# A change to a kernel

A Trainium2 kernel in raw Bass. Each change is traced through the code before it is run; then its result is given, and at the end why.

## The inputs

From the reference program:

~~~python
kernel_name = 'mk_adaln_d2_jaxref_r8_25f4c0'
~~~

The reference program's inputs, by name, type and shape:

~~~text
L0_attn_x: float32 [4, 512, 256]
L0_attn_wq: float32 [256, 256]
L0_attn_bq: float32 [256]
L0_attn_wk: float32 [256, 256]
L0_attn_bk: float32 [256]
L0_attn_wv: float32 [256, 256]
L0_attn_bv: float32 [256]
L0_attn_wo: float32 [256, 256]
L0_attn_bo: float32 [256]
L0_ffn_gate_w: float32 [256, 8]
L0_ffn_w_gate: float32 [8, 256, 176]
L0_ffn_w_up: float32 [8, 256, 176]
L0_ffn_w_down: float32 [8, 176, 256]
L0_ffn_sw_gate: float32 [256, 352]
L0_ffn_sw_up: float32 [256, 352]
L0_ffn_sw_down: float32 [352, 256]
L0_c: float32 [4, 256]
L0_wmod: float32 [256, 1536]
L1_attn_w_q: float32 [256, 2048]
L1_attn_w_kv: float32 [256, 1024]
L1_attn_w_dense: float32 [2048, 256]
L1_ffn_gate_w: float32 [32, 256]
L1_ffn_w1: float32 [32, 128, 256]
L1_ffn_w2: float32 [32, 256, 128]
L1_ffn_w3: float32 [32, 128, 256]
L1_ffn_sw1: float32 [256, 256]
L1_ffn_sw2: float32 [256, 256]
L1_ffn_sw3: float32 [256, 256]
L1_c: float32 [4, 256]
L1_wmod: float32 [256, 1536]
~~~

## The kernel

This version passes the check below. Parts that the changes do not touch are left out, as marked.

~~~python
from contextlib import ExitStack
import numpy as np
import concourse.bass as bass
from concourse import mybir
ALU = mybir.AluOpType
ACT = mybir.ActivationFunctionType
AX = mybir.AxisListType
F32 = mybir.dt.float32
F32R = mybir.dt.float32r
I32 = mybir.dt.int32
U32 = mybir.dt.uint32
P = 128
B, S, D = 4, 512, 256
KT = D // P
TT = S // P
# ... lines 16 to 18 left out
H0, HD0 = 16, 16
GROUP0 = 4
HALF0 = H0 // 4
# ... lines 22 to 27 left out
ROW = D + 2
# ... lines 29 to 32 left out
        self.sem, self.n = sem, 0
    def up(self, by=1):
        self.n += by
        return self.sem, self.n
class Banks:
    def __init__(self, first, n):
        self.first, self.n, self.turn = first, n, 0
        self.free = {first + i: None for i in range(n)}
        self.had = {}
    def next(self):
        for _ in range(self.n):
            bank = self.first + self.turn % self.n
            self.turn += 1
            if bank not in self.had or self.free[bank] is not self.had[bank]:
                self.had[bank] = self.free[bank]
                return bank
        raise AssertionError("no bank is free at this step")
class Kernel:
    def __init__(self, nc, ins, out, stack):
        self.nc, self.ins, self.out, self.stack = nc, ins, out, stack
        self.pe, self.dve, self.act, self.pool, self.sp = nc.tensor, nc.vector, nc.scalar, nc.gpsimd, nc.sync
        self.psum = stack.enter_context(nc.psum_tensor("psum", [P, 8, 512], F32))
# ... lines 55 to 58 left out
        self.mod = [self.sb(stack, f"mod{l}", [P, 12, B]) for l in range(2)]
# ... lines 60 to 63 left out
        self.eps = self.sb(stack, "eps", [P, 1])
        self.c = self.sb(stack, "c", [P, 2, KT, B])
        self.silu_c = self.sb(stack, "silu_c", [P, 2, KT, B])
# ... lines 67 to 74 stand in the diff
            self.fills += [(l, a, min(10, n - a)) for a in range(0, n, 10)]
            self.slots.append(nc.dram_tensor(f"slots{l}", (slot_tiles(n_exp, picked) * P, ROW), F32).ap())
            self.results.append(nc.dram_tensor(f"results{l}", (NT * P * picked, D), F32).ap())
    def sb(self, stack, name, shape, dtype=F32):
        return stack.enter_context(self.nc.sbuf_tensor(name, shape, dtype))
    def sem(self, name):
        if name not in self.counts:
            self.counts[name] = Count(self.stack.enter_context(self.nc.semaphore(name)))
        return self.counts[name]
# ... lines 84 to 94 left out
def begin(k):
    sp, act, pool, ins = k.sp, k.act, k.pool, k.ins
    x_in = ins["x"].rearrange("b (t p) d -> p (b t) d", p=P)
    first, ident = k.sem("dma_x0"), k.sem("dma_ident")
    act.dma_start(k.x[:, 0:TT, :], x_in[:, 0:TT, :]).then_inc(first.sem, 16)
    x0 = first.up(16)
    act.dma_start(k.ident[:, :], ins["ident"]).then_inc(ident.sem, 16)
# ... lines 102 to 112 left out
def load_rest_of_x(k):
    sp, rest = k.sp, k.sem("dma_x")
    x_in = k.ins["x"].rearrange("b (t p) d -> p (b t) d", p=P)
    for b in range(1, B):
        tiles = slice(b * TT, (b + 1) * TT)
        sp.dma_start(k.x[:, tiles, :], x_in[:, tiles, :]).then_inc(rest.sem, 16)
        rest.up(16)
    for t in range(TT, NT):
        k.x_ready[t] = (rest.sem, rest.n)
def fill_slots(k, j, after):
    sp = k.sp
    l, lo, n = k.fills[j]
    fill = k.sem(f"dma_fill{l}")
    if j == 0:
        sp.wait_ge(*k.empty_ready)
    sp.wait_ge(*after)
# ... lines 129 to 164 stand in the diff
        vec.up()
        dve.tensor_scalar(sign, g, 0.0, 2.0, ALU.is_ge, ALU.mult).then_inc(vec.sem, 1)
        dve.wait_ge(*vec.up())
        dve.tensor_tensor(mag, g, neg, ALU.max).then_inc(vec.sem, 1)
        dve.wait_ge(*vec.up())
# ... lines 170 to 177 stand in the diff
        self.xn = k.sb(stack, f"xn_{tag}", [P, n_xn, D])
        self.h32 = k.sb(stack, f"h32_{tag}", [P, n_32, KT, S])
        if n_split:
            self.hh = k.sb(stack, f"h_hi_{tag}", [P, n_split, KT, S], F32R)
# ... lines 182 to 188 stand in the diff
        self.split_free = [None] * max(n_split, 1)
        self.n_xn, self.xn_of = 0, {}
    def vector_stats(self, tiles):
        k, dve, s = self.k, self.k.dve, self.s_stat
        if self.s_xn.n:
            dve.wait_ge(self.s_xn.sem, self.s_xn.n)
        for i, tile in enumerate(tiles):
            if i == 0 or k.x_ready[tile] != k.x_ready[tiles[i - 1]]:
                dve.wait_ge(*k.x_ready[tile])
            dve.bn_stats(k.stats[:, i, :], k.x[:, tile, :]).then_inc(s.sem, 1)
            s.up()
        dve.wait_ge(s.sem, s.n)
        for i in range(len(tiles)):
            dve.bn_aggr(k.mv[:, i, :], k.stats[:, i, :]).then_inc(s.sem, 1)
            s.up()
        self.n = len(tiles)
        self.stats = s.sem, s.n
    def scalar_sd(self):
        k, act = self.k, self.k.act
        act.wait_ge(*k.eps_ready)
        act.wait_ge(*self.stats)
        act.activation(k.lnw[:, 0, 0:self.n], k.mv[:, 0:self.n, 1], ACT.Sqrt,
                       bias=k.eps[:, 0:1]).then_inc(self.s_sd.sem, 1)
        self.sd = self.s_sd.up()
    def vector_rstd(self):
        k, dve, s, n = self.k, self.k.dve, self.s_rstd, self.n
        var = k.mv[:, 0:n, 1]
        sd, r, a, c, rstd = (k.lnw[:, i, 0:n] for i in range(5))
        dve.wait_ge(*self.sd)
        dve.reciprocal(r, sd).then_inc(s.sem, 1)
        dve.wait_ge(*s.up())
        dve.scalar_tensor_tensor(a, var, LN_EPS, r, ALU.add, ALU.mult).then_inc(s.sem, 1)
        dve.wait_ge(*s.up())
        dve.tensor_tensor(c, a, r, ALU.mult).then_inc(s.sem, 1)
        dve.wait_ge(*s.up())
        dve.tensor_scalar(a, c, -0.5, 1.5, ALU.mult, ALU.add).then_inc(s.sem, 1)
        dve.wait_ge(*s.up())
        dve.tensor_tensor(rstd, a, r, ALU.mult).then_inc(s.sem, 1)
        dve.wait_ge(*s.up())
    def vector_xn(self, b, t, at):
# ... lines 229 to 232 left out
        dve.tensor_scalar(self.xn[:, n, :], k.x[:, b * TT + t, :], k.mv[:, at, 0:1], k.lnw[:, 4, at:at + 1],
                          ALU.subtract, ALU.mult).then_inc(self.s_xn.sem, 1)
        self.xn_of[b, t] = n, self.s_xn.up()
    def tensor_turn(self, b, t, banks):
        k, pe = self.k, self.k.pe
        if t == 0:
            self.banks[b] = [banks.next() for _ in range(KT)]
            for bank in self.banks[b]:
                if banks.free[bank]:
                    pe.wait_ge(*banks.free[bank])
        n, ready = self.xn_of[b, t]
        pe.wait_ge(*ready)
        for i in range(KT):
            mm = pe.transpose(k.psum[:, self.banks[b][i], t * P:(t + 1) * P], self.xn[:, n, i * P:(i + 1) * P],
                              k.ident[:, :])
        mm.then_inc(self.s_xT.sem, 1)
        self.xn_free[n] = self.turned[b] = self.s_xT.up()
    def vector_h(self, b, banks, free=None):
# ... lines 251 to 262 stand in the diff
        if self.split_free[slot]:
            act.wait_ge(*self.split_free[slot])
        for i in range(KT):
            act.wait_ge(*self.h_ready[b, i])
            act.activation(self.hh[:, slot, i, :], self.h32[:, b % self.n_32, i, :],
                           ACT.Copy).then_inc(self.s_hi.sem, 1)
            self.h_ready[b, i, "hi"] = self.s_hi.up()
    def gpsimd_lo(self, b):
        k, pool, slot = self.k, self.k.pool, b % self.n_split
        for i in range(KT):
            pool.wait_ge(*self.h_ready[b, i, "hi"])
            pool.tensor_tensor(self.hl[:, slot, i, :], self.h32[:, b % self.n_32, i, :], self.hh[:, slot, i, :],
                               ALU.subtract).then_inc(self.s_lo.sem, 1)
            self.split_ready[b] = self.s_lo.up()
    def split(self, b, i, cols=slice(0, S)):
        return self.hh[:, b % self.n_split, i, cols], self.hl[:, b % self.n_split, i, cols]
def tensor_residual(k, yT, half, bank, ready):
    pe, done = k.pe, k.sem("pe_yT")
# ... lines 281 to 286 left out
    mm.then_inc(done.sem, 1)
    return done.up()
def vector_residual(k, b, half, bank, ready):
    dve, done = k.dve, k.sem("dve_x")
    lo = b * TT + half * (TT // 2)
    xs = k.x[:, lo:lo + TT // 2, :].rearrange("p t d -> p (t d)")
    dve.wait_ge(*ready)
    dve.tensor_tensor(xs, xs, k.psum[:, bank, :], ALU.add).then_inc(done.sem, 1)
# ... lines 295 to 298 left out
def attention0(k):
    ins, psum = k.ins, k.psum
    pe, dve, act, pool, sp = k.pe, k.dve, k.act, k.pool, k.sp
    with ExitStack() as st:
        sb = lambda name, shape, dt=F32: k.sb(st, "a0_" + name, shape, dt)
        NH, NET, NW = 3, 3, 3 * D
# ... lines 305 to 307 left out
        stk = sb("stk", [P, 2, NH, HALF0, S], F32R)
        v = sb("v", [P, B, TT, H0, 32])
        nmax = sb("nmax", [P, 2, TT, GROUP0])
        ncol = sb("ncol", [P, 2, TT, P], F32R)
        nrow = sb("nrow", [8, 2, S], F32R)
        et = sb("et", [P, NET, GROUP0, S])
# ... lines 314 to 316 left out
        norm = Norm(k, early, "a0", 0, 0, 2, 1, n_xn=TT)
        w_hi, w_lo = eb("w_hi", [P, KT * NW], F32R), eb("w_lo", [P, KT * NW], F32R)
        rope, bias = eb("rope", [P, 3, S]), eb("bias", [P, 4])
        qk = eb("qk", [P, 2, 4, S], F32R)
# ... lines 321 to 324 left out
        s_small, s_const = k.sem("dma_small"), k.sem("pool_a0_const")
# ... lines 326 to 328 left out
        s_to, s_stk = [k.sem(f"dma_qk{i}") for i in range(2)], [k.sem(f"dma_stk{i}") for i in range(NH)]
        s_s, s_max, s_ncol, s_nT, s_nrow = k.sem("pe_s"), k.sem("dve_max"), k.sem("pool_ncol"), k.sem("pe_nT"), k.sem("act_nrow")
        s_nmax = [k.sem(f"dma_nmax{i}") for i in range(2)]
        s_sT, s_e, s_pv = k.sem("pe_sT"), k.sem("act_e"), k.sem("pe_pv")
        s_cT, s_rinv, s_ctxn, s_ctx = k.sem("dve_cT"), k.sem("dve_rinv"), k.sem("pool_ctx"), k.sem("dve_ctx")
        s_ctxhi, s_ctxlo = k.sem("act_ctx_hi"), k.sem("pool_ctx_lo")
# ... lines 335 to 341 stand in the diff
        stage_in = {}
        def stage(j):
            at = KT * 6 * D + j * S
            return flat[:, at:at + S]
        def w(i, a, z):
            return w_hi[:, i * NW + a:i * NW + z], w_lo[:, i * NW + a:i * NW + z]
        def sync_stage(j):
            src, hi, lo, c = staged[j]
            one = k.sem(f"dma_stage{j}")
            sp.dma_start(stage(j), src[:, c * S:(c + 1) * S]).then_inc(one.sem, 16)
            stage_in[j] = one.up(16)
        def scalar_stage(j):
            src, hi, lo, c = staged[j]
            act.wait_ge(*stage_in[j])
            act.activation(hi[:, c * S:(c + 1) * S], stage(j), ACT.Copy).then_inc(s_whi.sem, 1)
            stage_in[j, "hi"] = s_whi.up()
        def gpsimd_stage(j):
            src, hi, lo, c = staged[j]
            pool.wait_ge(*stage_in[j, "hi"])
# ... lines 361 to 373 stand in the diff
        sp.dma_start(bias[:, :], ins["b0_qk"]).then_inc(s_small.sem, 16)
        s_small.up(16)
        sp.dma_start(bo[:, :], ins["b0_o"]).then_inc(s_small.sem, 16)
# ... lines 377 to 402 stand in the diff
            pe.wait_ge(*small)
            for j in (n_w, n_w + 1):
                pe.wait_ge(*stage_in[j])
            if g.free[bank]:
                pe.wait_ge(*g.free[bank])
            for m in range(KT):
                for gr in range(GROUP0):
                    c = (gr % 2) * D + m * P
                    mm = pe.matmul(psum[:, bank, m:m + 1], stage(n_w + gr // 2)[:, c:c + P], bvp[:, gr:gr + 1],
# ... lines 412 to 414 left out
        def vector_bias(bank, ready):
            dve.wait_ge(*ready)
            dve.tensor_tensor(bo[:, :], bo[:, :], psum[:, bank, 0:KT], ALU.add).then_inc(s_ot.sem, 1)
# ... lines 418 to 421 left out
        def tensor_qk(b, i, odd):
# ... lines 423 to 425 left out
            pe.wait_ge(*norm.split_ready[b])
            if (b, i, odd) == (0, 0, 0):
                pe.wait_ge(*w_ready)
            col = (2 * i + odd) * P
            for kt in range(KT):
                mm = k.mm3(psum[:, n, :], w(kt, col, col + P), norm.split(b, kt), kt == 0, kt == KT - 1)
            mm.then_inc(s_qk.sem, 1)
            qk_done[b, i, odd] = s_qk.up()
        def scalar_rope(b, i):
            n = qk_bank[b, i, 1]
            if work_free[i]:
# ... lines 437 to 443 stand in the diff
            g.free[n] = o_ready[b, i] = s_ropeO.up()
        def vector_rope(b, i):
            n = qk_bank[b, i, 0]
            if work_free[i]:
# ... lines 448 to 454 stand in the diff
            g.free[n] = s_ropeE.up()
            dve.wait_ge(*o_ready[b, i])
            dve.tensor_tensor(turned[:, i, 2, :], turned[:, i, 1, :], rope[:, 2, :], ALU.mult).then_inc(s_ropeE.sem, 1)
            dve.wait_ge(*s_ropeE.up())
            dve.tensor_tensor(turned[:, i, 2, :], turned[:, i, 0, :], turned[:, i, 2, :],
                              ALU.add).then_inc(s_ropeE.sem, 1)
            e_ready[b, i] = s_ropeE.up()
        def scalar_halves(b, i):
# ... lines 463 to 465 left out
            act.activation(qk[:, i, 2, :], turned[:, i, 1, :], ACT.Copy).then_inc(s_qkhi.sem, 1)
            hi_ready[b, i, 1] = s_qkhi.up()
            act.wait_ge(*e_ready[b, i])
            act.activation(qk[:, i, 0, :], turned[:, i, 2, :], ACT.Copy).then_inc(s_qkhi.sem, 1)
            hi_ready[b, i, 0] = s_qkhi.up()
        def gpsimd_halves(b, i):
            for odd in (1, 0):
                pool.wait_ge(*hi_ready[b, i, odd])
                pool.tensor_tensor(qk[:, i, 2 * odd + 1, :], turned[:, i, 2 - odd, :], qk[:, i, 2 * odd, :],
                                   ALU.subtract).then_inc(s_qklo.sem, 1)
# ... lines 476 to 486 stand in the diff
            if g.free[n]:
                pe.wait_ge(*g.free[n])
            for j in range(2):
                t = 2 * pair + j
                for kt in range(KT):
                    mm = k.mm3(psum[:, n, j * D:(j + 1) * D], norm.split(b, kt, slice(t * P, (t + 1) * P)),
                               w(kt, 2 * D, 3 * D), kt == 0, kt == KT - 1)
            mm.then_inc(s_v.sem, 1)
            v_done[b, pair] = s_v.up()
# ... lines 496 to 503 stand in the diff
            g.free[n] = v_ready[b] = s_vc.up()
# ... lines 505 to 540 stand in the diff
            n = 2 * (u % 2)
            if r == 0 and G >= 2:
                dve.wait_ge(*ncol_ready[G - 2])
            dve.wait_ge(*s_done[u])
            dve.tensor_reduce(nmax[:, G % 2, qt, 2 * p:2 * p + 2], psum[:, n:n + 2, :], AX.X, ALU.max,
                              negate=True).then_inc(s_max.sem, 1)
            max_done[u] = s_max.up()
        def gpsimd_ncol(G):
            pairs = ncol[:, G % 2, :, 0:2 * GROUP0].rearrange("p t (h x) -> p t h x", x=2)
            hi, lo = pairs[:, :, :, 0], pairs[:, :, :, 1]
            if G == 0:
                pool.wait_ge(*ncol_zero)
# ... lines 553 to 555 left out
            pool.tensor_copy(hi, nmax[:, G % 2]).then_inc(s_ncol.sem, 1)
            pool.wait_ge(*s_ncol.up())
            pool.tensor_tensor(lo, nmax[:, G % 2], hi, ALU.subtract).then_inc(s_ncol.sem, 1)
# ... lines 559 to 577 left out
        def gpsimd_nmax(G):
            pool.wait_ge(*nrow_ready[G])
            for p in range(2):
                pair = of(G, p)
# ... lines 582 to 587 left out
        def tensor_turned(G, r, hh):
            kt, p = divmod(r, 2)
            u = 2 * (8 * G + r) + hh
            if u >= 2:
                pe.wait_ge(*e_done[u - 2])
            else:
                pe.wait_ge(*g.free[4 + hh])
            if r == 0:
                pe.wait_ge(*nmax_in[G])
            if u == 0:
                pe.wait_ge(*ones_in)
            pair, rows = of(G, p), slice(64 * hh, 64 * hh + 50)
            pe.matmul(psum[:, 4 + hh, :], pair[rows, 1, kt * P:(kt + 1) * P], pair[rows, 0, :], start=True,
                      stop=True).then_inc(s_sT.sem, 1)
            sT_done[u] = s_sT.up()
            if G % 2 and r == 7:
                stk_free[G // 2] = sT_done[u]
        def scalar_exp(G, r, hh):
            kt, p = divmod(r, 2)
            u, n = 2 * (8 * G + r) + hh, TT * G + kt
            if u == 0:
                act.wait_ge(*stage_in[len(staged) - 1, "lo"])
                act.wait_ge(*lo_ready[B - 1, 1])
            if n >= NET and p == 0 and hh == 0:
                act.wait_ge(*pv_done[n - NET])
# ... lines 613 to 622 stand in the diff
                    pe.wait_ge(*g.free[6])
# ... lines 624 to 631 stand in the diff
        cT_done, rinv_done, ctxn_done, ctx_done, ctxhi_done, ctx_ready = ({} for _ in range(6))
        ctx_free = [None] * GROUP0
        blocks = cT[:, :].rearrange("p (c i) -> p c i", i=32)
        def vector_sums(G):
# ... lines 636 to 646 left out
            dve.reciprocal(rinv[:, :, :], blocks[:, :, HD0:HD0 + 1]).then_inc(s_rinv.sem, 1)
            rinv_done[G] = s_rinv.up()
        def gpsimd_normalise(G):
            pool.wait_ge(*rinv_done[G])
            pool.tensor_tensor(blocks[:, :, 0:HD0], blocks[:, :, 0:HD0],
                               rinv[:, :, :].broadcast_to([P, TT * 4, HD0]), ALU.mult).then_inc(s_ctxn.sem, 1)
# ... lines 653 to 659 left out
        def scalar_ctx(G):
            gr = G % GROUP0
            if ctx_free[gr]:
                act.wait_ge(*ctx_free[gr])
            act.wait_ge(*ctx_done[G])
            act.activation(ctx[:, 0, gr, :], ctx32[:, :], ACT.Copy).then_inc(s_ctxhi.sem, 1)
            ctxhi_done[G] = s_ctxhi.up()
        def gpsimd_ctx(G):
            gr = G % GROUP0
            pool.wait_ge(*ctxhi_done[G])
            pool.tensor_tensor(ctx[:, 1, gr, :], ctx32[:, :], ctx[:, 0, gr, :], ALU.subtract).then_inc(s_ctxlo.sem, 1)
# ... lines 671 to 673 left out
        def tensor_out(b, m):
# ... lines 675 to 677 left out
            if (b, m) == (0, 0):
                pe.wait_ge(*stage_in[len(staged) - 1, "lo"])
            pe.wait_ge(*ctx_ready[GROUP0 * b + GROUP0 - 1])
# ... lines 681 to 688 left out
        def vector_out(b, m):
# ... lines 690 to 692 left out
            dve.tensor_scalar(oT[:, m, :], psum[:, o_bank[b, m], :], bo[:, m:m + 1], k.gate[0][:, 0, m, b:b + 1],
                              ALU.add, ALU.mult).then_inc(s_ot.sem, 1)
            late.free[o_bank[b, m]] = ot_done[b] = s_ot.up()
        def tensor_back(b, half):
            y_bank[b, half] = n = late.next()
            if late.free[n]:
                pe.wait_ge(*late.free[n])
# ... lines 700 to 706 stand in the diff
                        tensor_qk(b - 1, i, odd)
            if b < B:
                for t in range(TT):
                    norm.tensor_turn(b, t, g)
        def early_tensor_v(b):
            if b:
# ... lines 713 to 723 stand in the diff
            if b == 1:
                vector_bias(*bias_at)
# ... lines 726 to 738 stand in the diff
                for i in range(2):
                    scalar_halves(b - 1, i)
                for half in range(2):
                    scalar_v(b - 1, half)
            if b < B:
                norm.scalar_hi(b)
            if b == 1:
                for j in range(n_w, len(staged)):
                    scalar_stage(j)
        def early_gpsimd(b):
            if b:
                for i in range(2):
# ... lines 751 to 759 stand in the diff
        def early_sync(b):
            if b:
                for i in range(2):
# ... lines 763 to 774 left out
        NG = B * H0 // GROUP0
        PER_BATCH = 8 * H0 // GROUP0
        NCOL_AT, NT_AT, EXP_AT, PV_AT, CTX_AT = 8, 9, 13, 16, 23
        OUT_AT, BACK_AT = (53, 55), (59, 61)
        late = Banks(7, 1)
        late.free[7] = g.free[7]
        def groups(s, at, n=1, every=1):
            for G in range(NG):
                r, rest = divmod(s - 8 * G - at, every)
# ... lines 784 to 797 stand in the diff
                d = s - PER_BATCH * b
                if d in OUT_AT:
                    tensor_out(b, OUT_AT.index(d))
                if d in BACK_AT:
                    tensor_back(b, BACK_AT.index(d))
        def vector(s):
            for G, r in groups(s, 0, 8):
                vector_max(G, r)
            for G, r in groups(s, CTX_AT):
# ... lines 807 to 823 left out
        def gpsimd(s):
# ... lines 825 to 832 left out
            half, rest = divmod(s + 18, 16)
# ... lines 834 to 849 left out
        self.kv = [sb(f"wkv_{x}", [P, KT * 2 * G1 * HD1], F32R) for x in ("hi", "lo")]
        self.q = [sb(f"wq_{x}", [P, KT * H1 * HD1], F32R) for x in ("hi", "lo")]
        self.stage = sb("stage", [P, 2, 512])
        self.s_in = [k.sem(f"dma_stage_a1{i}") for i in range(2)]
        self.s_hi, self.s_lo = k.sem("act_w1_hi"), k.sem("pool_w1_lo")
# ... lines 855 to 857 left out
        self.loaded, self.hi, self.lo = {}, {}, {}
# ... lines 859 to 861 left out
        sp, (src, halves, c) = self.k.sp, self.chunks[j]
# ... lines 863 to 865 left out
        self.loaded[j] = self.s_in[j % 2].up(16)
    def scalar_hi(self, j):
        act, (src, halves, c) = self.k.act, self.chunks[j]
# ... lines 869 to 871 left out
        self.hi[j] = self.s_hi.up()
    def gpsimd_lo(self, j):
        pool, (src, halves, c) = self.k.pool, self.chunks[j]
# ... lines 875 to 877 left out
        self.lo[j] = self.s_lo.up()
def attention1(k, weights):
    ins, psum = k.ins, k.psum
    pe, dve, act, pool, sp = k.pe, k.dve, k.act, k.pool, k.sp
    with ExitStack() as st:
        sb = lambda name, shape, dt=F32: k.sb(st, "a1_" + name, shape, dt)
        norm = Norm(k, st, "a1", 1, 0, 2, 1)
        NKV = 2 * G1 * HD1
        wkv, wq = weights.kv, weights.q
        wd = [sb(f"wd_{x}", [P, H1 * D], F32R) for x in ("hi", "lo")]
# ... lines 888 to 893 left out
        et = sb("et", [P, 2, TT, S])
# ... lines 895 to 900 left out
        s_s, s_max, s_e, s_turn = k.sem("pe_s"), k.sem("dve_max"), k.sem("act_e"), k.sem("pe_turn")
# ... lines 902 to 910 left out
        def pair(w_, a, z):
# ... lines 912 to 965 left out
        def scalar_q(b, h):
# ... lines 967 to 969 left out
            act.activation(q[:, h % 2, 0, :], psum[:, q_bank[b, h], :], ACT.Copy,
                           scale=-SCALE1).then_inc(s_qhi.sem, 1)
# ... lines 972 to 977 left out
        s_done, max_done, e_done, norm_done, turn_done, et_done = {}, {}, {}, {}, {}, {}
# ... lines 979 to 981 left out
        def tensor_scores(u):
            b, h, qt = place(u)
            n, W, i = u % 2, (qt + 1) * P, h % 2
            if u >= 2:
                pe.wait_ge(*e_done[u - 2])
            if qt == 0:
                pe.wait_ge(*q_ready[b, h])
            if qt == 0 and h % HPG1 == 0:
                pe.wait_ge(*k_ready[b, h // HPG1])
            mm = k.mm3(psum[:, n, 0:W], (q[:, i, 0, qt * P:W], q[:, i, 1, qt * P:W]),
                       (kT[:, h // HPG1, 0, 0:W], kT[:, h // HPG1, 1, 0:W]), True, True)
            mm.then_inc(s_s.sem, 1)
            s_done[u] = s_s.up()
            if qt == TT - 1:
                q_free[i] = s_done[u]
                k_free[h // HPG1] = s_done[u]
        def vector_max(u):
            b, h, qt = place(u)
# ... lines 1000 to 1008 left out
        def scalar_exp(u):
            b, h, qt = place(u)
# ... lines 1011 to 1025 left out
        def tensor_turn(u):
            n, qt = 2 + u % 2, u % TT
# ... lines 1028 to 1034 left out
        def scalar_et(u):
            head, qt, W = u // TT, u % TT, (u % TT + 1) * P
# ... lines 1037 to 1045 left out
        def tensor_pv(b, h, kt):
            i = (H1 * b + h) % 2
            if kt == 0:
                pv_bank[b, h] = n = g.next()
                if g.free[n]:
                    pe.wait_ge(*g.free[n])
                if h == 0:
                    pe.wait_ge(*v_ready[b])
                pe.wait_ge(*et_done[U * b + TT * h + TT - 1])
            n = pv_bank[b, h]
            mm = pe.matmul(psum[:, n, kt * P:S], v[:, b % 2, kt, h // HPG1 * HD1:(h // HPG1 + 1) * HD1],
                           et[:, i, kt, kt * P:S], start=(kt == 0), stop=(kt == TT - 1), skip_group_check=True)
            if kt == TT - 1:
                mm.then_inc(s_pv.sem, 1)
                et_free[i] = pv_done[b, h] = s_pv.up()
                if h == H1 - 1:
                    v_free[b % 2] = pv_done[b, h]
# ... lines 1063 to 1215 left out
def mixture(k, l, n_exp, picked, hid, last, weights1=None):
    ins, psum = k.ins, k.psum
    pe, dve, act, pool, sp = k.pe, k.dve, k.act, k.pool, k.sp
# ... lines 1219 to 1224 left out
    with outer:
        sb = lambda name, shape, dt=F32: k.sb(outer, f"m{l}_" + name, shape, dt)
        norm = Norm(k, outer, f"m{l}", l, 1, 0, B)
# ... lines 1228 to 1231 left out
        silu, hd = sb("silu", [P, 2, hid]), sb("hid", [P, 2, hid])
# ... lines 1233 to 1244 left out
        s_xs, s_to = [k.sem(f"dma_xs{i}") for i in range(5)], k.sem("dve_to")
        s_xsT, s_xTc, s_ys = k.sem("pe_xsT"), k.sem("act_xsT"), k.sem("act_ys")
        s_out = [k.sem(f"dma_results{i}") for i in range(4)]
        banks, gu_banks, hT_banks, y_banks = Banks(0, 2), Banks(2, 2), Banks(4, 2), Banks(6, 2)
# ... lines 1249 to 1257 left out
        with route:
# ... lines 1259 to 1272 left out
            NROWS = 3
# ... lines 1274 to 1276 left out
            NX, NY, NI = 5, 4, 16
# ... lines 1278 to 1281 left out
            sp.dma_start(before[:, :], ins["before"]).then_inc(s_before.sem, 16)
# ... lines 1283 to 1387 left out
            n_picks, n_t, end, other, first = (per[:, i, :] for i in range(5))
# ... lines 1389 to 1452 left out
                dve.tensor_scalar(w_at[:, :], psum[0:1, at["bank"], 0:P], float(WE), None,
                                  ALU.mult).then_inc(s_places.sem, 1)
                banks.free[at["bank"]] = at["w_at"] = s_places.up()
            def vector_weights(b):
                s, of = s_places, slice(b * TT, (b + 1) * TT)
# ... lines 1458 to 1615 left out
            def scalar_ys(i):
# ... lines 1617 to 1620 left out
                act.activation(ys[:, i % NY, :], psum[:, y_bank[i], 0:D], ACT.Copy,
                               scale=to[:, i % NI, 1:2]).then_inc(s_ys.sem, 1)
# ... lines 1623 to 1632 left out
            SH, ROWS_AT, PER_ROW = B + 7, B + 6, max(1, picked // 2)
# ... lines 1634 to 1664 left out
            def vector(s):
# ... lines 1666 to 1681 left out
                t, odd = divmod(s - ROWS_AT, PER_ROW)
# ... lines 1683 to 1697 left out
            def scalar(s):
# ... lines 1699 to 1705 left out
                t, odd = divmod(s - ROWS_AT, PER_ROW)
# ... lines 1707 to 1729 left out
            def gpsimd(s):
                t, odd = divmod(s - ROWS_AT, PER_ROW)
# ... lines 1732 to 1744 left out
            for s in range(SL + n_tiles + 3):
# ... lines 1746 to 1748 left out
                if 1 <= s < 1 + B:
                    for t in range(TT):
                        norm.vector_xn(s - 1, t, (s - 1) * TT + t)
# ... lines 1752 to 1759 stand in the diff
        k.barrier()
        with ExitStack() as combine:
            cb = lambda name, shape, dt=F32: k.sb(combine, f"l{l}_" + name, shape, dt)
            NR, NA = 6, 4
# ... lines 1764 to 1769 left out
            def sync_res(t):
                if t >= NR:
                    sp.wait_ge(*res_free[t - NR])
# ... lines 1773 to 1775 left out
            def vector_sum(t):
                a, width, src = acc[:, t % NA, :], picked * D, res[:, t % NR, :]
                dve.wait_ge(*res_in[t])
                while width > D:
                    width //= 2
                    dve.tensor_tensor(a[:, 0:width], src[:, 0:width], src[:, width:2 * width],
                                      ALU.add).then_inc(s_cd.sem, 1)
                    dve.wait_ge(*s_cd.up())
                    res_free.setdefault(t, (s_cd.sem, s_cd.n))
                    src = a
                dve.tensor_tensor(a[:, 0:D], a[:, 0:D], gate_rows[:, t // TT, :], ALU.mult).then_inc(s_cd.sem, 1)
                acc_done[t] = s_cd.up()
            def gpsimd_sum(t):
                a, width, src = acc[:, t % NA, :], picked * D, res[:, t % NR, :]
# ... lines 1790 to 1792 left out
                while width > D:
# ... lines 1794 to 1798 left out
                    src = a
# ... lines 1800 to 1848 left out
def pack_experts(gate, up, down):
    e, _, h = gate.shape
# ... lines 1851 to 1900 left out
~~~

## The check

Each version is built for the chip and then run in the instruction-level simulator with its race detector on. The run must end, and the outputs must be finite and agree with the reference within bounds. A version can fail by a data race, a semaphore race, a deadlock, NaN or inf, wrong values, a read of memory that it has not written, or a refusal by the build. The simulator fills memory that was never written with NaN and refuses most reads of bytes that still belong to an earlier tile.

## Change 1, to the kernel above

~~~diff
--- before.py
+++ after.py
@@ -67,8 +67,8 @@
         self.gate_work = self.sb(stack, "gate_work", [P, 2, 3, 2, KT, B])
         self.empty = self.sb(stack, "empty", [P, ROW])
         self.x_ready = {}
-        self.mod_ready = {}
-        self.stacks = nc.dram_tensor("stacks", (B, 2, 2, 6, P // 2, S), F32).ap()
+        self.mod_ready, self.mod_in = {}, {}
+        self.stacks = nc.dram_tensor("stacks", (B, 2, 2, 2, 2, P // 2, S), F32).ap()
         self.slots, self.results, self.fills, self.slots_ready = [], [], [], {}
         for l, (n_exp, picked) in enumerate(((E0, K0), (E1, K1))):
             n = slot_tiles(n_exp, picked)
@@ -129,36 +129,52 @@
     sp.dma_start(k.slots[l][lo * P:(lo + n) * P, :].rearrange("(n p) c -> p n c", p=P),
                  k.empty[:, :].unsqueeze(1).broadcast_to([P, n, ROW])).then_inc(fill.sem, 16)
     k.slots_ready[l] = fill.up(16)
-def modulation(k, l, w, bank, bank_free):
-    pe, dve, act, sp, ins = k.pe, k.dve, k.act, k.sp, k.ins
-    c, sc, mod = k.c, k.silu_c, k.mod[l]
-    loaded, silu, done, vec = k.sem(f"dma_mod{l}"), k.sem("act_silu_c"), k.sem("pe_mod"), k.sem("dve_mod")
-    sp.dma_start(c[:, l], ins[f"c{l}"]).then_inc(loaded.sem, 16)
-    loaded.up(16)
-    sp.dma_start(w, ins[f"wmod{l}"].rearrange("(k p) n -> p k n", p=P)).then_inc(loaded.sem, 16)
-    loaded.up(16)
-    act.wait_ge(loaded.sem, loaded.n)
-    act.activation(sc[:, l], c[:, l], ACT.Silu).then_inc(silu.sem, 1)
-    silu_c = silu.up()
+FIRST, REST = range(0, 4), range(4, 12)
+def load_modulation(k, l, w, parts):
+    sp, ins = k.sp, k.ins
+    src = ins[f"wmod{l}"].rearrange("(k p) n -> p k n", p=P)
+    for n, part in enumerate(parts):
+        loaded = k.sem(f"dma_mod{l}_{n}")
+        if n == 0:
+            sp.dma_start(k.c[:, l], ins[f"c{l}"]).then_inc(loaded.sem, 16)
+            loaded.up(16)
+        cols = slice(part[0] * P, (part[-1] + 1) * P)
+        sp.dma_start(w[:, :, cols], src[:, :, cols]).then_inc(loaded.sem, 16)
+        k.mod_in[l, part[0]] = loaded.up(16)
+def scalar_modulation(k, l, first):
+    act, silu = k.act, k.sem("act_silu_c")
+    act.wait_ge(*k.mod_in[l, first])
+    act.activation(k.silu_c[:, l], k.c[:, l], ACT.Silu).then_inc(silu.sem, 1)
+    k.silu_ready = silu.up()
+def tensor_modulation(k, l, w, part, bank, bank_free):
+    pe, done = k.pe, k.sem("pe_mod")
     if bank_free:
         pe.wait_ge(*bank_free)
-    pe.wait_ge(*silu_c)
-    ps = k.psum[:, bank, 0:12 * B].rearrange("p (m b) -> p m b", b=B)
-    for m in range(12):
+    pe.wait_ge(*k.silu_ready)
+    pe.wait_ge(*k.mod_in[l, part[0]])
+    for m in part:
         for i in range(KT):
-            mm = pe.matmul(ps[:, m, :], w[:, i, m * P:(m + 1) * P], sc[:, l, i, :], start=(i == 0),
-                           stop=(i == KT - 1))
+            mm = pe.matmul(k.psum[:, bank, m * B:(m + 1) * B], w[:, i, m * P:(m + 1) * P], k.silu_c[:, l, i, :],
+                           start=(i == 0), stop=(i == KT - 1))
     mm.then_inc(done.sem, 1)
-    t_mm = done.up()
-    dve.wait_ge(*t_mm)
-    dve.tensor_copy(mod[:, :, :], ps).then_inc(vec.sem, 1)
+    k.mod_done = done.up()
+    return k.mod_done
+def vector_modulation(k, l, part, bank):
+    dve, mod, vec = k.dve, k.mod[l], k.sem("dve_mod")
+    lo, hi = part[0], part[-1] + 1
+    dve.wait_ge(*k.mod_done)
+    dve.tensor_copy(mod[:, lo:hi, :], k.psum[:, bank, lo * B:hi * B].rearrange("p (m b) -> p m b", b=B)
+                    ).then_inc(vec.sem, 1)
     bank_read = vec.up()
     dve.wait_ge(*bank_read)
     for j in (1, 4):
-        v = mod[:, 2 * j:2 * j + 2, :]
-        dve.tensor_scalar(v, v, 1.0, None, ALU.add).then_inc(vec.sem, 1)
-        vec.up()
+        if 2 * j in part:
+            v = mod[:, 2 * j:2 * j + 2, :]
+            dve.tensor_scalar(v, v, 1.0, None, ALU.add).then_inc(vec.sem, 1)
+            k.mod_ready[l, j // 3] = vec.up()
     for n, j in enumerate((2, 5)):
+        if 2 * j not in part:
+            continue
         g = mod[:, 2 * j:2 * j + 2, :]
         neg, sign, mag = (k.gate_work[:, l, i, n] for i in range(3))
         dve.tensor_scalar(neg, g, -1.0, None, ALU.mult).then_inc(vec.sem, 1)
@@ -170,8 +186,8 @@
         dve.tensor_scalar(neg, mag, 0.25, None, ALU.max).then_inc(vec.sem, 1)
         dve.wait_ge(*vec.up())
         dve.scalar_tensor_tensor(k.gate[l][:, n], sign, -1.0, neg, ALU.add, ALU.mult).then_inc(vec.sem, 1)
-        k.mod_ready[l] = vec.up()
-    return t_mm, bank_read
+        vec.up()
+    return bank_read
 class Norm:
     def __init__(self, k, stack, tag, l, which, n_split, n_32, n_xn=2):
         self.k, self.l, self.which, self.n_split, self.n_32 = k, l, which, n_split, n_32
@@ -182,7 +198,7 @@
             self.hl = k.sb(stack, f"h_lo_{tag}", [P, n_split, KT, S], F32R)
         self.s_stat, self.s_sd, self.s_rstd = k.sem("dve_stats"), k.sem("act_sd"), k.sem("dve_rstd")
         self.s_xn, self.s_xT, self.s_h = k.sem("dve_xn"), k.sem("pe_xT"), k.sem("dve_h")
-        self.s_hi, self.s_lo = k.sem("act_h_hi"), k.sem("pool_h_lo")
+        self.s_hi, self.s_lo, self.s_ha = k.sem("act_h_hi"), k.sem("pool_h_lo"), k.sem("act_h")
         self.xn_free = [None] * n_xn
         self.turned, self.h_ready, self.split_ready = {}, {}, {}
         self.banks = {}
@@ -251,12 +267,22 @@
         k, dve, j, mod, s = self.k, self.k.dve, 3 * self.which, self.k.mod[self.l], self.s_h
         if free:
             dve.wait_ge(*free)
-        dve.wait_ge(*k.mod_ready[self.l])
+        dve.wait_ge(*k.mod_ready[self.l, self.which])
         dve.wait_ge(*self.turned[b])
         for i in range(KT):
             dve.tensor_scalar(self.h32[:, b % self.n_32, i, :], k.psum[:, self.banks[b][i], :],
                               mod[:, 2 * (j + 1) + i, b:b + 1], mod[:, 2 * j + i, b:b + 1],
                               ALU.mult, ALU.add).then_inc(s.sem, 1)
+            banks.free[self.banks[b][i]] = self.h_ready[b, i] = s.up()
+    def scalar_h(self, b, banks, free=None):
+        k, act, j, mod, s = self.k, self.k.act, 3 * self.which, self.k.mod[self.l], self.s_ha
+        if free:
+            act.wait_ge(*free)
+        act.wait_ge(*k.mod_ready[self.l, self.which])
+        act.wait_ge(*self.turned[b])
+        for i in range(KT):
+            act.activation(self.h32[:, b % self.n_32, i, :], k.psum[:, self.banks[b][i], :], ACT.Identity,
+                           bias=mod[:, 2 * j + i, b:b + 1], scale=mod[:, 2 * (j + 1) + i, b:b + 1]).then_inc(s.sem, 1)
             banks.free[self.banks[b][i]] = self.h_ready[b, i] = s.up()
     def scalar_hi(self, b):
         k, act, slot = self.k, self.k.act, b % self.n_split
@@ -335,7 +361,7 @@
         s_o, s_ot = k.sem("pe_o"), k.sem("dve_o")
         flat = et[:, :, :, :].rearrange("p a b c -> p (a b c)")
         turned = flat[:, 0:6 * S].rearrange("p (i x s) -> p i x s", i=2, x=3)
-        wmod = flat[:, 0:KT * 6 * D].rearrange("p (k n) -> p k n", k=KT)
+        wmod = v[:, 2:4].rearrange("p b t h c -> p (b t h c)")[:, 0:KT * 6 * D].rearrange("p (k n) -> p k n", k=KT)
         staged = [(ins["w0_qkv"], w_hi, w_lo, c) for c in range(KT * NW // S)]
         staged += [(ins["w0_o"], wo_hi, wo_lo, c) for c in range(GROUP0 * D // S)]
         n_w = KT * NW // S
@@ -361,13 +387,8 @@
             pool.tensor_tensor(lo[:, c * S:(c + 1) * S], stage(j), hi[:, c * S:(c + 1) * S],
                                ALU.subtract).then_inc(s_wlo.sem, 1)
             stage_in[j, "lo"] = s_wlo.up()
-        g = Banks(0, 8)
-        norm.vector_stats(range(TT))
-        norm.scalar_sd()
-        norm.vector_rstd()
-        first = g.next()
-        wmod_read, g.free[first] = modulation(k, 0, wmod, first, None)
-        for j in range(len(staged)):
+        load_modulation(k, 0, wmod, (FIRST,))
+        for j in range(n_w):
             sync_stage(j)
         sp.dma_start(rope[:, :, :], ins["rope"]).then_inc(s_small.sem, 16)
         s_small.up(16)
@@ -377,26 +398,38 @@
         s_small.up(16)
         sp.dma_start(bvp[:, :], ins["b0_v"]).then_inc(s_small.sem, 16)
         small = s_small.up(16)
+        load_rest_of_x(k)
+        src = ins["wmod0"].rearrange("(k p) n -> p k n", p=P)
+        s_rest = k.sem("dma_mod0_rest")
+        sp.dma_start(wmod[:, :, REST[0] * P:], src[:, :, REST[0] * P:]).then_inc(s_rest.sem, 16)
+        k.mod_in[0, REST[0]] = s_rest.up(16)
+        for j in range(n_w, len(staged)):
+            sync_stage(j)
         s_ones = k.sem("dma_ones")
+        pool.memset(ncol[:, :, :, :].rearrange("p a b c -> p (a b c)").bitcast(F32), 0.0).then_inc(s_const.sem, 1)
+        ncol_zero = s_const.up()
         for row in (48, 112):
             pool.dma_start(stk[row:row + 2, 1].rearrange("p a b c -> p (a b c)"),
                            ins["ones"].bitcast(F32R)).then_inc(s_ones.sem, 16)
             ones_in = s_ones.up(16)
-        load_rest_of_x(k)
-        pool.memset(v[:, :, :, :, :].rearrange("p a b c d -> p (a b c d)"), 1.0).then_inc(s_const.sem, 1)
-        v_ones = s_const.up()
-        pool.memset(ncol[:, :, :, :].rearrange("p a b c -> p (a b c)").bitcast(F32), 0.0).then_inc(s_const.sem, 1)
-        ncol_zero = s_const.up()
-        pool.wait_ge(*small)
-        pool.tensor_scalar(bias[:, 1:2], bias[:, 1:2], HD0 ** -0.5, None, ALU.mult).then_inc(s_const.sem, 1)
-        bias_ready = s_const.up()
         act.wait_ge(*k.ident_ready)
         act.activation(ident_r[:, :], k.ident[:, :], ACT.Copy).then_inc(s_ident.sem, 1)
         ident_r_ready = s_ident.up()
+        scalar_modulation(k, 0, FIRST[0])
+        norm.vector_stats(range(TT))
+        norm.scalar_sd()
         for j in range(n_w):
             scalar_stage(j)
             gpsimd_stage(j)
         w_ready = stage_in[n_w - 1, "lo"]
+        pool.wait_ge(*small)
+        pool.tensor_scalar(bias[:, 1:2], bias[:, 1:2], HD0 ** -0.5, None, ALU.mult).then_inc(s_const.sem, 1)
+        bias_ready = s_const.up()
+        pool.memset(v[:, 0:2].rearrange("p a b c d -> p (a b c d)"), 1.0).then_inc(s_const.sem, 1)
+        v_ones = {0: s_const.up()}
+        g = Banks(0, 8)
+        mod_bank = [g.next()]
+        tensor_modulation(k, 0, wmod, FIRST, mod_bank[0], None)
         pe.wait_ge(*k.ident_ready)
         def tensor_bias():
             bank = g.next()
@@ -437,7 +470,6 @@
                 act.wait_ge(*work_free[i])
             if (b, i) == (0, 0):
                 act.wait_ge(*bias_ready)
-                act.wait_ge(*wmod_read)
             act.wait_ge(*qk_done[b, i, 1])
             act.activation(turned[:, i, 1, :], psum[:, n, :], ACT.Identity, bias=bias[:, 2 * i + 1:2 * i + 2],
                            scale=1.0 if i else HD0 ** -0.5).then_inc(s_ropeO.sem, 1)
@@ -448,7 +480,6 @@
                 dve.wait_ge(*work_free[i])
             if (b, i) == (0, 0):
                 dve.wait_ge(*bias_ready)
-                dve.wait_ge(*wmod_read)
             dve.wait_ge(*qk_done[b, i, 0])
             dve.scalar_tensor_tensor(turned[:, i, 0, :], psum[:, n, :], bias[:, 2 * i:2 * i + 1], rope[:, i, :],
                                      ALU.add, ALU.mult).then_inc(s_ropeE.sem, 1)
@@ -476,11 +507,11 @@
                 work_free[i] = lo_ready[b, i] = s_qklo.up()
         def sync_to(b, i):
             sp.wait_ge(*lo_ready[b, i])
-            for x, blocks in enumerate((((0, 1), (2,), (3, 4), (5,)), ((0, 2), (1,), (3, 5), (4,)))[i]):
-                for block in blocks:
+            for odd in range(2):
+                for x in range(2):
                     for hh in range(2):
-                        sp.dma_start(k.stacks[b, i, hh, block],
-                                     qk[64 * hh:64 * hh + 64, i, x, :].bitcast(F32)).then_inc(s_to[i].sem, 16)
+                        sp.dma_start(k.stacks[b, i, hh, x, odd], qk[64 * hh:64 * hh + 64, i, 2 * odd + x, :].bitcast(F32)
+                                     ).then_inc(s_to[i].sem, 16)
                         written[b, i] = qk_free[i] = s_to[i].up(16)
         def tensor_v(b, pair):
             v_bank[b, pair] = n = g.next()
@@ -496,8 +527,8 @@
             norm.split_free[b % 2] = v_done[b, pair]
         def scalar_v(b, pair):
             n = v_bank[b, pair]
-            if (b, pair) == (0, 0):
-                act.wait_ge(*v_ones)
+            if b in v_ones and pair == 0:
+                act.wait_ge(*v_ones[b])
             act.wait_ge(*v_done[b, pair])
             act.activation(v[:, b, 2 * pair:2 * pair + 2, :, 0:HD0],
                            psum[:, n, :].rearrange("p (t h c) -> p t h c", t=2, c=HD0), ACT.Copy).then_inc(s_vc.sem, 1)
@@ -505,36 +536,38 @@
         stk_in, stk_free = {}, {}
         def gpsimd_stack(half):
             b, slot = half // 2, half % NH
+            pairs = slice(HALF0 * (half % 2), HALF0 * (half % 2 + 1))
             if half >= NH:
                 pool.wait_ge(*stk_free[half - NH])
             for i in range(2):
                 pool.wait_ge(*written[b, i])
                 for hh in range(2):
-                    src = k.stacks[b, i, hh].bitcast(F32R).rearrange("k (i p) s -> (k i) p s", p=2 * HALF0)
-                    pool.dma_start(stk[64 * hh:64 * hh + 48, i, slot],
-                                   src[:, HALF0 * (half % 2):HALF0 * (half % 2 + 1), :]).then_inc(s_stk[slot].sem, 16)
+                    rows = k.stacks[b, i, hh].bitcast(F32R).rearrange("x o (r p) s -> (x o r) p s", p=2 * HALF0)
+                    dst = stk[64 * hh:64 * hh + 48, i, slot]
+                    twice, high = (dst[16:48], dst[0:16]) if i == 0 else (dst[0:32], dst[32:48])
+                    pool.dma_start(twice, rows[:, pairs, :]).then_inc(s_stk[slot].sem, 16)
+                    s_stk[slot].up(16)
+                    pool.dma_start(high, rows[0:16, pairs, :]).then_inc(s_stk[slot].sem, 16)
                     stk_in[half] = s_stk[slot].up(16)
         s_done, max_done, ncol_ready, nT_bank, nT_done, nrow_ready, nmax_in = ({} for _ in range(7))
         def of(G, p):
             return stk[:, :, (G // 2) % NH, 2 * (G % 2) + p]
-        def tensor_scores(G, r):
+        def tensor_scores(G, r, hh):
             p, qt = divmod(r, TT)
             u = 8 * G + r
             n = 2 * (u % 2)
-            if u >= 2:
+            if u < 2:
+                pe.wait_ge(*g.free[n + hh])
+            elif hh == 1:
                 pe.wait_ge(*max_done[u - 2])
-            else:
-                for bank in (n, n + 1):
-                    pe.wait_ge(*g.free[bank])
-            if r == 0:
+            if r == 0 and hh == 1:
                 pe.wait_ge(*stk_in[G // 2])
-            pair = of(G, p)
-            for hh in range(2):
-                rows = slice(64 * hh, 64 * hh + 48)
-                mm = pe.matmul(psum[:, n + hh, :], pair[rows, 0, qt * P:(qt + 1) * P], pair[rows, 1, :], start=True,
-                               stop=True)
-            mm.then_inc(s_s.sem, 1)
-            s_done[u] = s_s.up()
+            pair, rows = of(G, p), slice(64 * hh, 64 * hh + 48)
+            mm = pe.matmul(psum[:, n + hh, :], pair[rows, 0, qt * P:(qt + 1) * P], pair[rows, 1, :], start=True,
+                           stop=True)
+            if hh == 0:
+                mm.then_inc(s_s.sem, 1)
+                s_done[u] = s_s.up()
         def vector_max(G, r):
             p, qt = divmod(r, TT)
             u = 8 * G + r
@@ -613,10 +646,11 @@
             act.wait_ge(*sT_done[u])
             act.activation(et[:, n % NET, 2 * p + hh, :], psum[:, 4 + hh, :], ACT.Exp).then_inc(s_e.sem, 1)
             e_done[u] = s_e.up()
-        def tensor_pv(G, kt):
+        def tensor_pv(G, kt, half):
             b, gr = divmod(G, H0 // GROUP0)
             n = TT * G + kt
-            if kt == 0:
+            q = slice(half * S // 2, (half + 1) * S // 2)
+            if kt == 0 and half == 0:
                 if G:
                     pe.wait_ge(*cT_done[G - 1])
                 else:
@@ -624,8 +658,8 @@
                 pe.wait_ge(*v_ready[b])
             pe.wait_ge(*e_done[4 * n + 3])
             for j in range(GROUP0):
-                mm = pe.matmul(psum[32 * j:32 * j + 32, 6, :], v[:, b, kt, GROUP0 * gr + j, :],
-                               et[:, n % NET, j, :], start=(kt == 0), stop=(kt == TT - 1),
+                mm = pe.matmul(psum[32 * j:32 * j + 32, 6, q], v[:, b, kt, GROUP0 * gr + j, :],
+                               et[:, n % NET, j, q], start=(kt == 0), stop=(kt == TT - 1),
                                tile_position=(0, 32 * j), skip_group_check=True)
             mm.then_inc(s_pv.sem, 1)
             pv_done[n] = s_pv.up()
@@ -700,7 +734,14 @@
             oT_free[0] = y_done[b, half] = tensor_residual(k, oT, half, n, ot_done[b])
         def vector_back(b, half):
             late.free[y_bank[b, half]] = vector_residual(k, b, half, y_bank[b, half], y_done[b, half])
+        def gpsimd_ones():
+            pool.wait_ge(*k.mod_done)
+            pool.memset(v[:, 2:4].rearrange("p a b c d -> p (a b c d)"), 1.0).then_inc(s_const.sem, 1)
+            v_ones[2] = s_const.up()
         def early_tensor(b):
+            if b == 2:
+                mod_bank[:] = [g.next()]
+                tensor_modulation(k, 0, wmod, REST, mod_bank[0], g.free[mod_bank[0]])
             if b:
                 for i in range(2):
                     for odd in (1, 0):
@@ -713,11 +754,12 @@
                 for half in range(2):
                     tensor_v(b - 1, half)
         def early_vector_norm(b):
-            if 0 < b < B:
+            if b < B:
                 norm.vector_rstd()
-            if b < B:
                 for t in range(TT):
                     norm.vector_xn(b, t, t)
+            if b == 0:
+                g.free[mod_bank[0]] = vector_modulation(k, 0, FIRST, mod_bank[0])
             if b + 1 < B:
                 norm.vector_stats(range((b + 1) * TT, (b + 2) * TT))
         def early_vector(b):
@@ -726,13 +768,15 @@
             if b:
                 for i in range(2):
                     vector_rope(b - 1, i)
-            if b < B:
-                norm.vector_h(b, g, norm.split_ready.get(b - 1))
+            if b == 2:
+                g.free[mod_bank[0]] = vector_modulation(k, 0, REST, mod_bank[0])
         def early_scalar_rope(b):
             if b:
                 scalar_rope(b - 1, 0)
                 scalar_rope(b - 1, 1)
         def early_scalar(b):
+            if b < B:
+                norm.scalar_h(b, g, norm.split_ready.get(b - 1))
             if b + 1 < B:
                 norm.scalar_sd()
             if b:
@@ -751,9 +795,11 @@
                     gpsimd_halves(b - 1, i)
             if b == 2:
                 gpsimd_stack(0)
-                gpsimd_stack(1)
             if b < B:
                 norm.gpsimd_lo(b)
+            if b == 2:
+                gpsimd_ones()
+                gpsimd_stack(1)
             if b == 1:
                 for j in range(n_w, len(staged)):
                     gpsimd_stage(j)
@@ -784,14 +830,14 @@
                 if 0 <= r < n and rest == 0:
                     yield G, r
         def tensor(s):
-            for G, r in groups(s, EXP_AT, 8):
-                tensor_turned(G, r, 0)
-            for G, r in groups(s, 0, 8):
-                tensor_scores(G, r)
-            for G, r in groups(s, EXP_AT, 8):
-                tensor_turned(G, r, 1)
-            for G, kt in groups(s, PV_AT, TT, 2):
-                tensor_pv(G, kt)
+            for hh in range(2):
+                for G, r in groups(s, EXP_AT, 8):
+                    tensor_turned(G, r, hh)
+                for G, r in groups(s, 0, 8):
+                    tensor_scores(G, r, 1 - hh)
+                if hh == 0:
+                    for G, r in groups(s, PV_AT, 8):
+                        tensor_pv(G, *divmod(r, 2))
             for G, r in groups(s, NT_AT):
                 tensor_nT(G)
             for b in range(B):
@@ -1752,8 +1798,11 @@
                         norm.tensor_turn(s - 1, t, banks)
                     norm.vector_h(s - 1, banks)
                 if s == SH + 2 and not last:
+                    load_modulation(k, l + 1, wmod, [range(12)])
+                    scalar_modulation(k, l + 1, 0)
                     n = y_banks.next()
-                    y_banks.free[n] = modulation(k, l + 1, wmod[:, :, :], n, y_banks.free[n])[1]
+                    tensor_modulation(k, l + 1, wmod, range(12), n, y_banks.free[n])
+                    y_banks.free[n] = vector_modulation(k, l + 1, range(12), n)
                 scalar(s)
                 vector_late(s)
                 gpsimd(s)
~~~

### Trace

**Step 1. The diff in order.**
- `stacks` changes from six blocks to `[B,2,2,2,2,64,S]`; `mod_in` is new.
- `modulation` becomes `load_`, `scalar_`, `tensor_` and `vector_modulation` over FIRST 0..3 and REST 4..11, with `mod_ready[l, which]`.
- `Norm` gains `s_ha` and `scalar_h`, where ScalarE does scale and shift from PSUM into `h32`.
- In attention0, `wmod` moves from `et` to `v[:, 2:4]`. The v memset splits into `v_ones[0]` and `v_ones[2]`, and loads, stages and memsets are reordered.
- The `wmod_read` waits go.
- `sync_to` writes each qk part once; `gpsimd_stack` does the duplication with two DMAs per (i, hh).
- `tensor_scores` takes `hh`. `tensor_pv` takes `half`, writing columns `q` of bank 6.
- The `early_*` functions run REST at b == 2, `scalar_h` per batch, and `gpsimd_ones`.
- `tensor(s)` interleaves anew. The mixture calls the four modulation parts.

**Step 2. The stack layout.** Do the six 8-row blocks still pair? The old blocks for q were eh, eh, el, oh, oh, ol and for k eh, el, eh, oh, ol, oh. The new `rows` is "x o r" with p = 8, giving 2·2·8 = 32 rows: eh, oh, el, ol. For i = 0, `dst[16:48]` takes all 32 and `dst[0:16]` takes eh, oh: q = eh, oh, eh, oh, el, ol. For i = 1, `dst[0:32]` takes all and `dst[32:48]` takes eh, oh: k = eh, oh, el, ol, eh, oh. The products are hi·hi, hi·lo, lo·hi for both parities, as before. Each DMA adds 16, and `stk_in[half]` holds the total of all eight, so the wait needs every one.

**Step 3. Modulation parts.** FIRST contains m = 2, so j = 1 sets `mod_ready[0, 0]`; REST contains 8, so j = 4 sets `mod_ready[0, 4 // 3]`, key (0, 1). `scalar_h` with which = 0 reads m 0..3, all from FIRST. Its wait value lies after the copy and the add on the same counter, so both are covered. For l = 1, `range(12)` sets both keys. Is gate n = 0 still completed before `vector_out`? Its increment is below the counts waited on in the n = 1 pass (`dve.wait_ge(*vec.up())`), so DVE has passed it. Gate n = 1 has no such later wait nearby; its readers are in left-out lines.

**Step 4. `wmod` in `v`.** `v[:, 2:4]` holds 2·4·16·32 = 4096 floats; `[:, 0:3072]` fits. FIRST is written by DMA on `dma_mod0_0`, whose total of 32 covers both `c` and the weights; REST uses its own `dma_mod0_rest`. Who overwrites it? `gpsimd_ones` memsets after `pool.wait_ge(*k.mod_done)`, and it is emitted at b == 2. `early_tensor(2)` must be emitted before for `k.mod_done` to be REST's value; the calling loop is left out. Then `scalar_v` for b = 2 waits on `v_ones[2]`, since `b in v_ones and pair == 0`; b = 3 follows on the same ScalarE queue. Dropping `wmod_read` is consistent: `turned` occupies `flat[:, 0:3072]`, which no weights use now, and stages start at 3072.

**Step 5. `scalar_h`.** It reads PSUM after `turned[b]`, with per-partition bias and scale in SBUF, which ScalarE permits. Overwriting `h32` waits on `split_ready.get(b - 1)`, the last GpSimd subtraction, which itself follows the hi copies. Closed by `act.wait_ge(*free)`.

**Step 6. Bank turns.** At b == 2 one bank is taken by REST before the qk banks, and is freed by `vector_modulation` in `early_vector`. Whether a later `g.next()` would meet it before that depends on the left-out loop order; nothing printed shows a failure.

**Step 7. Scores in two calls.** In a step, hh = 0 of the loop calls `tensor_scores(G, r, 1)`, and hh = 1 calls `tensor_scores(G, r, 0)`. Does the wait come first? `elif hh == 1` waits on `max_done[u - 2]` before bank n + 1 is written, and bank n follows in queue order. For u = 0 and 1 each bank waits on its own `g.free[n + hh]`. The increment sits on hh == 0, the later matmul; the Trainium skill's TensorE page says matmuls complete in program order, so `s_done[u]` covers both banks.

**Step 8. `tensor_pv` timing.** `groups(s, PV_AT, 8)` with `divmod(r, 2)` gives (0,0), (0,1), (1,0), (1,1), … (3,1) at s = 8G+16 … 8G+23. `pv_done[n]` ends as the half 1 value. `scalar_exp` for block kt, at s = 8G+13+2kt, needs block n − 3, whose half 1 is emitted at 8G+11+2kt, so the name is current by then. `vector_sums` falls at 8G+23, the same step as (3,1); the call order within the step is left out.

**Step 9. `tensor_pv` accumulation.** Two column halves now accumulate in one bank: is each partial sum kept? The lines are `psum[32 * j:32 * j + 32, 6, q]` and `start=(kt == 0)`. Both halves of a given j lie in bank 6, quadrant j. Tracing G = 0, j = 0:
- (0,0): start set, clears the region, writes columns 0:256, sets their bits.
- (0,1): start set again. By the skill's PSUM page a `first_mm` clears the written-bits of the whole 2 KiB bank on the quadrants written, not just the output's columns. The bits of 0:256 become clear, data kept; then 256:512 is written and its bits set.
- (1,0): start is False, columns 0:256 have clear bits, so the matmul overwrites. The kt = 0 sum is lost.
- (1,1): bits set, adds correctly.
- (2,0), (3,0): add onto kt = 1 only.

Before the change one matmul covered all 512 columns, so one start served each quadrant. The j loop does not interfere, since each j has its own quadrant. `skip_group_check=True` asks for no group check on these matmuls.

**Step 10. Effect.** For query columns 0:256 of every group both numerator and the ones column's sum miss keys 0:127. The quotient stays finite, a softmax over 384 of 512 keys. That enters `ctx`, `oT`, then `x` through the residual for tiles 0 and 1 of each batch, and can also alter the expert choice downstream. With random inputs a missing quarter of the keys is well beyond rounding.

**Step 11. Weighing.** The lost kt = 0 partial sum is certain on every schedule, because TensorE order fixes it. The other open places (call order around REST, the same-step `vector_sums`) rest on unseen lines and showed no fault. The forecast is a run that ends with finite but wrong outputs.

Verdict before the run: it gives wrong values (chance of passing: 5 in 100).

### Result

The version produced NaN or inf.

~~~text
NonfiniteError: a0_rinv has 32 nonfinite elements, 0.09765625%
~~~

## Trying a fix

Step 9 found it. The 32 nonfinite elements of `a0_rinv` come from `dve.reciprocal`, likely on ones-column sums of zero: the lost kt = 0 sum held the maximum and the remaining exponentials underflowed. A repair can give bank 6 one start per quadrant and group.

~~~diff
--- before.py
+++ after.py
@@ -660,5 +660,5 @@
             for j in range(GROUP0):
                 mm = pe.matmul(psum[32 * j:32 * j + 32, 6, q], v[:, b, kt, GROUP0 * gr + j, :],
-                               et[:, n % NET, j, q], start=(kt == 0), stop=(kt == TT - 1),
+                               et[:, n % NET, j, q], start=(kt == 0 and half == 0), stop=(kt == TT - 1),
                                tile_position=(0, 32 * j), skip_group_check=True)
             mm.then_inc(s_pv.sem, 1)
~~~

Half 0 at kt = 0 clears each quadrant's bits across bank 6. Half 1 then finds columns 256:512 clear and overwrites, and every later matmul adds to its own columns. No count, wait or space changes. The remaining risks are a fault hidden so far, such as `vector_sums` sharing step 8G+23 with the last half, and the unseen call order around REST. Passing is likely. Chance of passing: 87 in 100.

The patched version passed the check.

The pass confirms that the second start in bank 6 caused the failure; that the nonfinite values arose as zero sums was not shown by a separate run. The message's 32 elements at 0.09765625% imply 32768 elements in all, which is the size of the view `rinv[:, :, :].broadcast_to([P, TT * 4, HD0])` (128 · 16 · 16), so they are probably two reciprocals, each counted 16 times. The patched version was not run on a chip. The patch cures the fault: both column halves, the waits and the interleaving stay, and nothing is given up. The call order around REST and the order of `vector_sums` within its step rest on left-out lines, so the forecast could only name them as risks.

## Why change 1 failed

The rule is from the Trainium skill's PSUM page: a matmul with `first_mm` clears the written-bits of the whole 2 KiB bank on the quadrants it writes, and a later matmul without it overwrites where a bit is clear. Before the change, one matmul covered all 512 columns of its quadrant. A chip would be harmed too: the page reports this loss as measured, with no error raised.

The trace in hindsight. Step 9 found the fault. Step 10 went wrong: "The quotient stays finite, a softmax over 384 of 512 keys." It assumed that the remaining sum is positive without checking the scale of its terms. The maximum is taken over all keys (`psum[:, n:n + 2, :], AX.X, ALU.max`), so the term equal to 1 may belong to a dropped key, and nothing printed keeps the other terms from underflowing. The sum then goes into `dve.reciprocal` with no floor in the printed lines, so inf was a possible outcome wherever scores are sharp. Step 11 repeated the error with "finite but wrong outputs".

The counts that matter hold on recounting: the 4096 floats of `v[:, 2:4]` in step 4, the eight stack DMAs per half in step 2 and the step numbers of `tensor_pv` in step 8. The places left open in step 11 showed no fault when the patched version ran.

To carry over. When an accumulating matmul is split by columns within one PSUM bank and quadrant, and the parts' accumulations are open at the same time, only the first matmul issued there may carry start. Parts that run one after the other, each finished before the next starts, may each carry their own. When softmax terms are lost after the maximum was taken over all keys, check whether the remaining sum can reach 0 before a reciprocal.
